# A change to a kernel

A Trainium2 kernel in raw Bass. Each change is traced through the code before it is run; then its result is given, and at the end why.

## The inputs

From the reference program:

~~~python
kernel_name = 'mk_adj_resnorm_d1_adj_r2_06c082'
_drawn_inputs = setup_inputs
def setup_inputs(seed: int=0):
    np.random.seed(seed)
    _w = jnp.asarray
    def _rec_inputs():
        import jax
        import jax.numpy as jnp
        _gk = jax.random.key(seed)
        x = -0.0002928 + 1 * jax.random.normal(jax.random.fold_in(_gk, 1), (8, 2048, 128), jnp.float32)
        _a = jax.random.bernoulli(jax.random.fold_in(_gk, 2), 0.0078125, (8, 2048, 2048))
        _a = jnp.logical_or(_a, jnp.eye(2048, dtype=bool))
        _af = _a.astype(jnp.float32)
        _af = _af * jax.random.uniform(jax.random.fold_in(_gk, 3), (8, 2048, 2048), jnp.float32, 0.05, 1)
        adj = _af
        return (x, adj)
    x, adj = _rec_inputs()
    def _L0_gnn_setup():
        import jax, jax.numpy as jnp
        import numpy as np
        ALPHA = 0.2
        MLP_ALPHA = 0.01
        EPS = 1e-05
        def leaky(x, a):
            return jnp.where(x >= 0, x, a * x)
        key = jax.random.key(seed)
        ks = jax.random.split(key, 12)
        B, N, FIN, FOUT, K = (4, 2048, 128, 128, 64)
        s = 0.05
        return {'h': jax.random.normal(ks[0], (B, N, FIN), jnp.float32), 'adj': jax.random.uniform(ks[1], (B, N, N), jnp.float32), 'W': jax.random.normal(ks[2], (FIN, FOUT), jnp.float32) * s, 'a': jax.random.normal(ks[3], (FOUT, 1), jnp.float32) * s, 'ln_g': jnp.ones((FOUT,), jnp.float32), 'ln_b': jnp.zeros((FOUT,), jnp.float32), 'W1': jax.random.normal(ks[4], (FOUT, FOUT), jnp.float32) * s, 'b1': jnp.zeros((FOUT,), jnp.float32), 'W2': jax.random.normal(ks[5], (FOUT, FOUT), jnp.float32) * s, 'b2': jnp.zeros((FOUT,), jnp.float32), 'W3': jax.random.normal(ks[6], (FOUT, FOUT), jnp.float32) * s, 'b3': jnp.zeros((FOUT,), jnp.float32), 'k': K}
    _L0_gnn_all = _L0_gnn_setup()
    _L0_gnn_in = {k: v for k, v in _L0_gnn_all.items() if k in ('W', 'a', 'ln_g', 'ln_b', 'W1', 'b1', 'W2', 'b2', 'W3', 'b3')}
    del _L0_gnn_all
    return {'x': x, 'adj': adj, 'L0_gnn_W': _L0_gnn_in['W'], 'L0_gnn_a': _L0_gnn_in['a'], 'L0_gnn_ln_g': _L0_gnn_in['ln_g'], 'L0_gnn_ln_b': _L0_gnn_in['ln_b'], 'L0_gnn_W1': _L0_gnn_in['W1'], 'L0_gnn_b1': _L0_gnn_in['b1'], 'L0_gnn_W2': _L0_gnn_in['W2'], 'L0_gnn_b2': _L0_gnn_in['b2'], 'L0_gnn_W3': _L0_gnn_in['W3'], 'L0_gnn_b3': _L0_gnn_in['b3']}
def setup_inputs(seed=0):
    import zlib
    import numpy as np
    out = dict(_drawn_inputs(seed))
    spreads = {'L0_gnn_ln_g': (1.0, 0.2),
     'L0_gnn_ln_b': (0.0, 0.1),
     'L0_gnn_b1': (0.0, 0.1),
     'L0_gnn_b2': (0.0, 0.1),
     'L0_gnn_b3': (0.0, 0.1)}
    factors = {'adj': 6.205, 'L0_gnn_a': 5.857}
    for name, (base, spread) in spreads.items():
        noise = np.random.default_rng([zlib.crc32(name.encode()), seed]).standard_normal(out[name].shape)
        drawn = base * np.exp(spread * noise) if base else spread * noise
        out[name] = jnp.asarray(drawn.astype(out[name].dtype))
    for name, factor in factors.items():
        out[name] = (out[name] * factor).astype(out[name].dtype)
    return out
~~~

## The kernel

This version passes the check below.

~~~python
import concourse.bass as bass
from concourse import mybir
from contextlib import ExitStack
B, N, F, BLK = 8, 2048, 128, 64
P = 128
TG = 4
ROWS = TG * P
GROUPS = B * N // ROWS
GPB = N // ROWS
BG = ROWS // BLK
EPS = 1e-5
SLOPE_E, SLOPE = 0.2, 0.01
FIRST, LAST = -3, GROUPS + 3
LOOP_FROM, LOOP_TO = 5, 29
class Group:
    def __init__(self, i, k):
        self.i, self.k = i, k
    def __add__(self, d):
        return Group(self.i, self.k + d)
    def __sub__(self, d):
        return Group(self.i, self.k - d)
    def real(self):
        return not isinstance(self.i, int) or 0 <= 4 * self.i + self.k < GROUPS
    def ring(self, size):
        return self.k % size
    def batch(self):
        return self.i + self.k // GPB
    def done(self, per=1):
        return self.i * (4 * per) + (self.k + 1) * per
    def dma_done(self, dmas=1):
        return (self.i + self.k // 4 + 1) * (16 * dmas)
def wait(eng, sem, group, per=1):
    if isinstance(group.i, int) and group.done(per) <= 0:
        return
    eng.wait_ge(sem, group.done(per))
def slots(eng, slot, late=0, before=None):
    for n in range(FIRST, LOOP_FROM - late):
        if before and n in before:
            before[n]()
        slot(Group(0, n))
    with eng.Fori(LOOP_FROM // 4, LOOP_TO // 4) as i:
        for k in range(4):
            slot(Group(i, LOOP_FROM % 4 + k - late))
    for n in range(LOOP_TO - late, LAST + 1):
        slot(Group(0, n))
def program(nc, x, adj, W, a, ln_g, ln_b, W1, b1, W2, b2, W3, b3, out):
    f32, bf16 = mybir.dt.float32, mybir.dt.bfloat16
    ALU, ACT, AX = mybir.AluOpType, mybir.ActivationFunctionType, mybir.AxisListType
    ctx = ExitStack()
    with ctx:
        def sb(name, shape, dt=f32):
            return ctx.enter_context(nc.sbuf_tensor(name, shape, dt))
        def ps(name, shape, dt=f32):
            return ctx.enter_context(nc.psum_tensor(name, shape, dt))
        def sem(name):
            return ctx.enter_context(nc.semaphore(name))
        W_sb, W1_sb, W2_sb, W3_sb = (sb(f"{n}_sb", [P, F]) for n in ("W", "W1", "W2", "W3"))
        a_sb, b1_sb, b2_sb = (sb(f"{n}_sb", [P, 1]) for n in ("a", "b1", "b2"))
        g_bc, b_bc, b3_bc = (sb(f"{n}_bc", [P, F]) for n in ("g", "b", "b3"))
        WT = sb("WT", [P, F])
        WW1 = sb("WW1", [P, F])
        W2T, W23 = sb("W2T", [P, F]), sb("W23", [P, F])
        wa_bc = sb("wa_bc", [P, F])
        a_wide = sb("a_wide", [P, P])
        Wc, W3c, b3c = sb("Wc", [P, F]), sb("W3c", [P, F]), sb("b3c", [P, F])
        wmean = sb("wmean", [P, 3])
        ident = sb("ident", [P, P])
        ones_f = sb("ones_f", [P, P])
        ones = sb("ones", [P, P], bf16)
        b3_hi, b3_mid, b3_lo = (sb(f"b3_{n}", [P, F], bf16) for n in ("hi", "mid", "lo"))
        b3_rest, b3_rest2 = sb("b3_rest", [P, F]), sb("b3_rest2", [P, F])
        b3_rows = sb("b3_rows", [P, TG, F], bf16)
        b3_sel = sb("b3_sel", [P, F])
        b3_sel2, b3_sel3, b3_all = sb("b3_sel2", [P, F]), sb("b3_sel3", [P, F]), sb("b3_all", [P, F])
        eps = sb("eps", [P, 1])
        xt = [sb(f"x{i}", [P, TG, F]) for i in range(4)]
        at = [sb(f"adj{i}", [P, TG, BLK]) for i in range(4)]
        xw = [sb(f"xw{i}", [P, TG, F]) for i in range(2)]
        e_x = [sb(f"e_x{i}", [P, TG]) for i in range(2)]
        e_lk = [sb(f"e_lk{i}", [P, TG]) for i in range(2)]
        score = [sb(f"score{i}", [P, TG, BLK]) for i in range(2)]
        smax = [sb(f"smax{i}", [P, TG]) for i in range(2)]
        prob = [sb(f"prob{i}", [P, TG, BLK]) for i in range(2)]
        psum_ = [sb(f"probsum{i}", [P, TG]) for i in range(2)]
        pinv = [sb(f"probinv{i}", [P, TG]) for i in range(2)]
        pT = [sb(f"pT{i}", [P, TG, 2, BLK]) for i in range(2)]
        sx = [sb(f"sx{i}", [P, ROWS]) for i in range(2)]
        y1 = [sb(f"y1_{i}", [P, ROWS]) for i in range(2)]
        y2 = [sb(f"y2_{i}", [P, ROWS]) for i in range(2)]
        up1 = [sb(f"up1_{i}", [P, ROWS]) for i in range(2)]
        b1_up, b2_up = sb("b1_up", [P, 1]), sb("b2_up", [P, 1])
        b1_s, b2_s, b2_all, b2_wide = sb("b1_s", [P, 1]), sb("b2_s", [P, 1]), sb("b2_all", [P, 1]), sb("b2_wide", [P, P])
        junk = sb("junk", [P, 2, TG, F])
        ssq = [sb(f"ssq{i}", [P, TG]) for i in range(2)]
        u = [sb(f"u{i}", [P, TG, F]) for i in range(4)]
        t1 = [sb(f"t{i}", [P, TG, F]) for i in range(2)]
        r = [sb(f"r{i}", [P, TG, F]) for i in range(2)]
        stats = sb("stats", [P, 2, TG, 6])
        mv = [sb(f"mv{i}", [P, TG, 2]) for i in range(2)]
        o = [sb(f"o{i}", [P, TG, F]) for i in range(4)]
        small = lambda n: [[sb(f"{n}{j}{i}", [P, TG]) for i in range(2)] for j in range(2)]
        var, lnv, y0, y0sq, corr, rstd = (small(n) for n in ("var", "lnv", "y0_", "y0sq", "corr", "rstd"))
        nmr = [sb(f"nmr{i}", [P, TG]) for i in range(2)]
        pt_ps = ps("pt_ps", [P, 512])
        sx_ps, y1_ps, y2_ps = ps("sx_ps", [P, 512]), ps("y1_ps", [P, 512]), ps("y2_ps", [P, 512])
        z_ps = [ps(f"z_ps{i}", [P, TG, F]) for i in range(4)]
        wa_loaded = sem("wa_loaded")
        w_loaded = sem("w_loaded")
        const_made = sem("const_made")
        W_turned, W2_turned = sem("W_turned"), sem("W2_turned")
        wa_done, ww1_done = sem("wa_done"), sem("ww1_done")
        b1w2_done, b2w3_done = sem("b1w2_done"), sem("b2w3_done")
        a_wide_made, WT_made, W2T_made = sem("a_wide_made"), sem("WT_made"), sem("W2T_made")
        wa_made = sem("wa_made")
        Wc_made, W3c_made, b1_made, ww1_made = sem("Wc_made"), sem("W3c_made"), sem("b1_made"), sem("ww1_made")
        b2_made, b3_made = sem("b2_made"), sem("b3_made")
        step = sem("step")
        x_loaded = [sem(f"x_loaded{i}") for i in range(4)]
        adj_loaded = [sem(f"adj_loaded{i}") for i in range(4)]
        stored = [sem(f"stored{i}") for i in range(4)]
        xw_made = sem("xw_made")
        e_summed = sem("e_summed")
        e_made = sem("e_made")
        scaled = sem("scaled")
        max_made = sem("max_made")
        shifted = sem("shifted")
        exp_made = sem("exp_made")
        sum_made = sem("sum_made")
        inv_made = sem("inv_made")
        prob_made = sem("prob_made")
        transposed = sem("transposed")
        pT_made = sem("pT_made")
        sx_done = sem("sx_done")
        sx_made = sem("sx_made")
        l1_done = sem("l1_done")
        up1_made = sem("up1_made")
        y1_made = sem("y1_made")
        l2_done = sem("l2_done")
        y2_made = sem("y2_made")
        z_done = sem("z_done")
        ssq_made = sem("ssq_made")
        u_made = sem("u_made")
        t_made = sem("t_made")
        r_made = sem("r_made")
        stats_made = sem("stats_made")
        mv_made = sem("mv_made")
        var_made, ln_made, y0_made, sq_made, corr_made, rstd_made = (
            [sem(f"{n}{j}") for j in range(2)]
            for n in ("var_made", "ln_made", "y0_made", "sq_made", "corr_made", "rstd_made"))
        nmr_made = sem("nmr_made")
        o_made = sem("o_made")
        x_flat = x.rearrange("b n f -> (b n) f")
        out_flat = out.rearrange("b n f -> (b n) f")
        def rows_of(flat, g):
            return bass.AP(tensor=flat.tensor, offset=g.i * (4 * ROWS * F) + g.k * (ROWS * F),
                           ap=[[F, P], [P * F, TG], [1, F]])
        def blocks_of(g, t):
            step = BLK * (N + 1)
            return bass.AP(tensor=adj.tensor, offset=g.batch() * (N * N) + ((g.k % GPB) * BG + t) * step,
                           ap=[[N, BLK], [2 * step, TG], [1, BLK]])
        def wide(v):
            return v[:, :].rearrange("p (s o) -> p s o", o=1).broadcast_to([P, TG, BLK])
        def each_tile(v):
            return v[:, :].rearrange("p (o f) -> p o f", o=1).broadcast_to([P, TG, F])
        block = ctx.enter_context(nc.Block())
        @block.sync
        def _(sync):
            def load(g):
                if not g.real():
                    return
                wait(sync, sx_done, g - 4)
                wait(sync, u_made, g - 4)
                sync.dma_start(xt[g.ring(4)][:, :, :], rows_of(x_flat, g)).then_inc(x_loaded[g.ring(4)], 16)
                wait(sync, scaled, g - 4)
                for t in range(2):
                    sync.dma_start(at[g.ring(4)][BLK * t:BLK * t + BLK, :, :],
                                   blocks_of(g, t)).then_inc(adj_loaded[g.ring(4)], 16)
            def slot(n):
                load(n + 4)
                g = n - 4
                if g.real():
                    wait(sync, o_made, g)
                    sync.dma_start(rows_of(out_flat, g), o[g.ring(4)][:, :, :]).then_inc(stored[g.ring(4)], 16)
            for dst, src in ((W_sb, W), (a_sb, a)):
                sync.dma_start(dst[:, :], src[:, :]).then_inc(wa_loaded, 16)
            load(Group(0, 0))
            column = lambda v: v.rearrange("(p o) -> p o", o=1)
            everywhere = lambda v: v.rearrange("(o f) -> o f", o=1).broadcast_to([P, F])
            for dst, src in ((W3_sb, W3), (b3_bc, everywhere(b3)), (b1_sb, column(b1)), (W1_sb, W1), (W2_sb, W2),
                             (b_bc, everywhere(ln_b)), (b2_sb, column(b2)), (g_bc, everywhere(ln_g))):
                sync.dma_start(dst[:, :], src[:, :]).then_inc(w_loaded, 16)
            slots(sync, slot, late=1)
            for k in range(4):
                sync.wait_ge(stored[k], 16 * (GROUPS // 4))
        @block.gpsimd
        def _(pool):
            pool.memset(ident[:, :], 0.0).then_inc(const_made, 1)
            pool.memset(ones_f[:, :], 1.0).then_inc(const_made, 1)
            pool.wait_ge(const_made, 1)
            pool.affine_select(out=ident[:, :], in_=ident[:, :], compare_op=ALU.not_equal, fill=1.0,
                               base=0, pattern=[[-1, P]], channel_multiplier=1).then_inc(const_made, 1)
            pool.memset(ones[:, :], 1.0).then_inc(const_made, 1)
            pool.memset(eps[:, :], EPS).then_inc(const_made, 1)
            pool.memset(b3_rows[:, :, :], 0.0).then_inc(const_made, 1)
            for i in range(2):
                pool.memset(pT[i][:, :, :, :], 0.0).then_inc(const_made, 1)
            pool.wait_ge(wa_made, 1)
            def slot(n):
                g = n - 4
                if g.real():
                    wait(pool, r_made, g)
                    if not isinstance(g.i, int) or g.k >= 4:
                        pool.wait_ge(stored[g.ring(4)], (g - 4).dma_done())
                g = n + 1
                if g.real():
                    wait(pool, inv_made, g)
                    wait(pool, exp_made, g)
                    pool.tensor_tensor(prob[g.ring(2)][:, :, :], prob[g.ring(2)][:, :, :],
                                       wide(pinv[g.ring(2)]), ALU.mult).then_inc(prob_made, 1)
                g = n + 2
                if g.real():
                    pool.wait_ge(adj_loaded[g.ring(4)], g.dma_done(2))
                    wait(pool, e_made, g)
                    wait(pool, exp_made, g - 2)
                    pool.tensor_tensor(score[g.ring(2)][:, :, :], at[g.ring(4)][:, :, :],
                                       wide(e_lk[g.ring(2)]), ALU.mult).then_inc(scaled, 1)
                g = n + 3
                if g.real():
                    pool.wait_ge(x_loaded[g.ring(4)], g.dma_done())
                    wait(pool, e_summed, g - 2)
                    pool.tensor_tensor(xw[g.ring(2)][:, :, :], xt[g.ring(4)][:, :, :], each_tile(wa_bc),
                                       ALU.mult).then_inc(xw_made, 1)
                g = n + 2
                if g.real():
                    wait(pool, max_made, g)
                    wait(pool, scaled, g)
                    pool.tensor_tensor(score[g.ring(2)][:, :, :], score[g.ring(2)][:, :, :],
                                       wide(smax[g.ring(2)]), ALU.subtract).then_inc(shifted, 1)
                g = n - 4
                if g.real():
                    pool.wait_ge(const_made, 8)
                    wait(pool, rstd_made[1], g)
                    wait(pool, nmr_made, g)
                    for s in range(TG):
                        last = pool.tensor_scalar(o[g.ring(4)][:, s, :], r[g.ring(2)][:, s, :],
                                                  rstd[1][g.ring(2)][:, s:s + 1], nmr[g.ring(2)][:, s:s + 1],
                                                  op0=ALU.mult, op1=ALU.add)
                    last.then_inc(o_made, 1)
            slots(pool, slot)
        @block.vector
        def _(dve):
            V = nc.vector
            steps = 0
            def then(instruction):
                nonlocal steps
                instruction.then_inc(step, 1)
                steps += 1
                dve.wait_ge(step, steps)
            def centre(j, src, dst, made):
                then(V.tensor_reduce(wmean[:, j:j + 1], src[:, :], op=ALU.add, axis=AX.X))
                then(V.tensor_scalar(wmean[:, j:j + 1], wmean[:, j:j + 1], 1.0 / F, None, op0=ALU.mult))
                V.tensor_scalar(dst[:, :], src[:, :], wmean[:, j:j + 1], None, op0=ALU.subtract).then_inc(made, 1)
            dve.wait_ge(wa_loaded, 32)
            dve.wait_ge(const_made, 8)
            V.tensor_scalar(a_wide[:, :], ones_f[:, :], a_sb[:, 0:1], None, op0=ALU.mult).then_inc(a_wide_made, 1)
            dve.wait_ge(W_turned, 1)
            V.tensor_copy(WT[:, :], sx_ps[:, 0:P]).then_inc(WT_made, 1)
            dve.wait_ge(wa_done, 1)
            V.tensor_copy(wa_bc[:, :], y1_ps[:, 0:F]).then_inc(wa_made, 1)
            centre(0, W_sb, Wc, Wc_made)
            def first_layer():
                dve.wait_ge(w_loaded, 16 * 8)
                V.tensor_scalar(b1_s[:, :], b1_sb[:, :], SLOPE, None, op0=ALU.mult).then_inc(b1_made, 1)
                V.tensor_scalar(b1_up[:, :], b1_sb[:, :], 1 - SLOPE, None, op0=ALU.mult).then_inc(b1_made, 1)
                dve.wait_ge(W2_turned, 1)
                V.tensor_copy(W2T[:, :], z_ps[0][:, 0, :]).then_inc(W2T_made, 1)
                dve.wait_ge(ww1_done, 1)
                V.tensor_copy(WW1[:, :], y2_ps[:, 0:F]).then_inc(ww1_made, 1)
                centre(1, W3_sb, W3c, W3c_made)
            def second_layer():
                dve.wait_ge(b1w2_done, 1)
                then(V.tensor_scalar(W23[:, :], z_ps[1][:, 0, :], SLOPE, None, op0=ALU.mult))
                then(V.tensor_tensor(b2_all[:, :], b2_sb[:, :], z_ps[1][:, 1, 0:1], ALU.add))
                then(V.tensor_scalar(b2_s[:, :], b2_all[:, :], SLOPE, None, op0=ALU.mult))
                V.tensor_scalar(b2_up[:, :], b2_all[:, :], 1 - SLOPE, None, op0=ALU.mult).then_inc(b2_made, 1)
                V.tensor_scalar(b2_wide[:, :], ones_f[:, :], b2_s[:, 0:1], None, op0=ALU.mult).then_inc(b2_made, 1)
            def third_layer():
                nonlocal steps
                centre(2, b3_bc, b3c, step)
                steps += 1
                dve.wait_ge(step, steps)
                dve.wait_ge(b2w3_done, 1)
                then(V.tensor_tensor(b3_all[:, :], b3c[:, :], z_ps[0][:, 0, :], ALU.add))
                then(V.tensor_copy(b3_hi[:, :], b3_all[:, :]))
                then(V.tensor_tensor(b3_rest[:, :], b3_all[:, :], b3_hi[:, :], ALU.subtract))
                then(V.tensor_copy(b3_mid[:, :], b3_rest[:, :]))
                then(V.tensor_tensor(b3_rest2[:, :], b3_rest[:, :], b3_mid[:, :], ALU.subtract))
                then(V.tensor_copy(b3_lo[:, :], b3_rest2[:, :]))
                then(V.tensor_scalar(b3_sel[:, :], b3_hi[:, :], ident[:, 0:1], None, op0=ALU.mult))
                then(V.scalar_tensor_tensor(b3_sel2[:, :], b3_mid[:, :], ident[:, 1:2], b3_sel[:, :],
                                            op0=ALU.mult, op1=ALU.add))
                then(V.scalar_tensor_tensor(b3_sel3[:, :], b3_lo[:, :], ident[:, 2:3], b3_sel2[:, :],
                                            op0=ALU.mult, op1=ALU.add))
                V.tensor_copy(b3_rows[:, :, :], each_tile(b3_sel3)).then_inc(b3_made, 1)
            def newton(j, g, step):
                q = g.ring(2)
                if step == 0:
                    wait(dve, y0_made[j], g)
                    V.tensor_tensor(y0sq[j][q][:, :], y0[j][q][:, :], y0[j][q][:, :], ALU.mult).then_inc(sq_made[j], 1)
                elif step == 1:
                    wait(dve, sq_made[j], g)
                    V.scalar_tensor_tensor(corr[j][q][:, :], y0sq[j][q][:, :], -0.5, var[j][q][:, :],
                                           op0=ALU.mult, op1=ALU.mult).then_inc(corr_made[j], 1)
                else:
                    wait(dve, corr_made[j], g)
                    V.scalar_tensor_tensor(rstd[j][q][:, :], corr[j][q][:, :], 1.5, y0[j][q][:, :],
                                           op0=ALU.add, op1=ALU.mult).then_inc(rstd_made[j], 1)
            def slot(n):
                up, front, ahead = n + 1, n + 2, n + 3
                n2, n3, n4 = n - 2, n - 3, n - 4
                if up.real():
                    q = up.ring(2)
                    wait(dve, exp_made, up)
                    V.tensor_reduce(psum_[q][:, :], prob[q][:, :, :], op=ALU.add, axis=AX.X).then_inc(sum_made, 1)
                if up.real():
                    q = up.ring(2)
                    wait(dve, sum_made, up)
                    V.reciprocal(pinv[q][:, :], psum_[q][:, :]).then_inc(inv_made, 1)
                if n.real():
                    dve.wait_ge(x_loaded[n.ring(4)], n.dma_done())
                    wait(dve, r_made, n - 4)
                    V.tensor_tensor(u[n.ring(4)][:, :, :], xt[n.ring(4)][:, :, :], each_tile(b_bc),
                                    ALU.add).then_inc(u_made, 1)
                if n3.real():
                    q = n3.ring(2)
                    wait(dve, rstd_made[0], n3)
                    wait(dve, r_made, n3 - 2)
                    for s in range(TG):
                        last = V.scalar_tensor_tensor(t1[q][:, s, :], z_ps[n3.ring(4)][:, s, :], rstd[0][q][:, s:s + 1],
                                                      g_bc[:, :], op0=ALU.mult, op1=ALU.mult)
                    last.then_inc(t_made, 1)
                if n4.real():
                    newton(1, n4, 0)
                if front.real():
                    q = front.ring(2)
                    wait(dve, scaled, front)
                    wait(dve, shifted, front - 2)
                    V.tensor_reduce(smax[q][:, :], score[q][:, :, :], op=ALU.max, axis=AX.X).then_inc(max_made, 1)
                if n4.real():
                    newton(1, n4, 1)
                if n3.real():
                    q = n3.ring(2)
                    wait(dve, t_made, n3)
                    wait(dve, u_made, n3)
                    wait(dve, o_made, n3 - 2)
                    V.tensor_tensor(r[q][:, :, :], t1[q][:, :, :], u[n3.ring(4)][:, :, :], ALU.add).then_inc(r_made, 1)
                if n4.real():
                    newton(1, n4, 2)
                if n3.real():
                    q = n3.ring(2)
                    wait(dve, r_made, n3)
                    wait(dve, mv_made, n3 - 2)
                    for s in range(TG):
                        last = V.bn_stats(stats[:, q, s, :], r[q][:, s, :])
                    last.then_inc(stats_made, 1)
                if n4.real():
                    q = n4.ring(2)
                    wait(dve, rstd_made[1], n4)
                    V.scalar_tensor_tensor(nmr[q][:, :], mv[q][:, :, 0], -1.0, rstd[1][q][:, :],
                                           op0=ALU.mult, op1=ALU.mult).then_inc(nmr_made, 1)
                if n2.real():
                    q = n2.ring(2)
                    wait(dve, ssq_made, n2, TG)
                    V.tensor_scalar(var[0][q][:, :], ssq[q][:, :], 1.0 / F, EPS, op0=ALU.mult,
                                    op1=ALU.add).then_inc(var_made[0], 1)
                if n.real():
                    q = n.ring(2)
                    wait(dve, up1_made, n)
                    wait(dve, z_done, n - 2)
                    V.scalar_tensor_tensor(y1[q][:, :], y1_ps[:, :], SLOPE, up1[q][:, :],
                                           op0=ALU.mult, op1=ALU.add).then_inc(y1_made, 1)
                if n3.real():
                    q = n3.ring(2)
                    dve.wait_ge(const_made, 8)
                    wait(dve, stats_made, n3)
                    wait(dve, nmr_made, n3 - 2)
                    for s in range(TG):
                        last = V.bn_aggr(mv[q][:, s, :], stats[:, q, s, :])
                    last.then_inc(mv_made, 1)
                if n2.real():
                    newton(0, n2, 0)
                if n3.real():
                    q = n3.ring(2)
                    wait(dve, mv_made, n3)
                    V.tensor_scalar(var[1][q][:, :], mv[q][:, :, 1], EPS, None, op0=ALU.add).then_inc(var_made[1], 1)
                if n2.real():
                    wait(dve, var_made[0], n2)
                    newton(0, n2, 1)
                if n2.real():
                    newton(0, n2, 2)
                if ahead.real():
                    q = ahead.ring(2)
                    wait(dve, e_summed, ahead)
                    wait(dve, scaled, ahead - 2)
                    V.scalar_tensor_tensor(e_lk[q][:, :], e_x[q][:, :], SLOPE_E, e_x[q][:, :],
                                           op0=ALU.mult, op1=ALU.max).then_inc(e_made, 1)
            slots(dve, slot, before={FIRST + 1: first_layer, 0: second_layer, 1: third_layer})
        @block.scalar
        def _(act):
            S = nc.scalar
            act.preload_act_table_set("natural_log_exp_and_others")
            def root(j, g):
                q = g.ring(2)
                wait(act, var_made[j], g)
                S.activation(lnv[j][q][:, :], var[j][q][:, :], ACT.Ln).then_inc(ln_made[j], 1)
            def root_exp(j, g):
                q = g.ring(2)
                wait(act, ln_made[j], g)
                if j == 0:
                    wait(act, rstd_made[j], g - 2)
                S.activation(y0[j][q][:, :], lnv[j][q][:, :], ACT.Exp, scale=-0.5).then_inc(y0_made[j], 1)
            def squares(g, tiles):
                q = g.ring(2)
                wait(act, z_done, g)
                wait(act, var_made[0], g - 2)
                for s in tiles:
                    wait(act, ssq_made, g - 2, TG)
                    S.activation(junk[:, q, s, :], z_ps[g.ring(4)][:, s, :], ACT.Square,
                                 accum_out=ssq[q][:, s:s + 1]).then_inc(ssq_made, 1)
            def slot(n):
                front, up, ahead, prev, n2, n4 = n + 2, n + 1, n + 3, n - 1, n - 2, n - 4
                if n2.real():
                    squares(n2, (0, 1))
                if n4.real():
                    root(1, n4)
                if n4.real():
                    root_exp(1, n4)
                if n.real():
                    q = n.ring(2)
                    wait(act, sx_done, n)
                    wait(act, z_done, n - 2)
                    S.activation(sx[q][:, :], sx_ps[:, :], ACT.Copy).then_inc(sx_made, 1)
                if n2.real():
                    squares(n2, (2, 3))
                    q = n2.ring(2)
                    wait(act, ssq_made, n2, TG)
                    S.activation(lnv[0][q][:, :], ssq[q][:, :], ACT.Ln, scale=1.0 / F, bias=eps[:, 0:1]).then_inc(ln_made[0], 1)
                if prev.real():
                    q = prev.ring(2)
                    wait(act, l2_done, prev)
                    wait(act, z_done, prev - 2)
                    S.activation(y2[q][:, :], y2_ps[:, :], ACT.Relu, bias=b2_up[:, 0:1],
                                 scale=1 - SLOPE).then_inc(y2_made, 1)
                if n.real():
                    q = n.ring(2)
                    wait(act, l1_done, n)
                    wait(act, y1_made, n - 2)
                    S.activation(up1[q][:, :], y1_ps[:, :], ACT.Relu, bias=b1_up[:, 0:1],
                                 scale=1 - SLOPE).then_inc(up1_made, 1)
                if n2.real():
                    root_exp(0, n2)
                if up.real():
                    q = up.ring(2)
                    wait(act, transposed, up)
                    wait(act, sx_done, up - 2)
                    for half in range(2):
                        for t in range(2):
                            last = S.activation(
                                pT[q][BLK * t:BLK * t + BLK, half:TG:2, t, :],
                                pt_ps[BLK * half:BLK * half + BLK, 0:2 * P].rearrange(
                                    "p (h t i) -> p h t i", h=2, t=2)[:, :, t, :], ACT.Copy)
                    last.then_inc(pT_made, 1)
                ahead = n + 3
                if ahead.real():
                    q = ahead.ring(2)
                    wait(act, xw_made, ahead)
                    wait(act, e_made, ahead - 2)
                    for s in range(TG):
                        last = S.activation(xw[q][:, s, :], xw[q][:, s, :], ACT.Identity, accum_out=e_x[q][:, s:s + 1])
                    last.then_inc(e_summed, 1)
                if front.real():
                    q = front.ring(2)
                    wait(act, shifted, front)
                    wait(act, transposed, front - 2)
                    S.activation(prob[q][:, :, :], score[q][:, :, :], ACT.Exp).then_inc(exp_made, 1)
            def eps_made():
                act.wait_ge(const_made, 8)
            def b1_ready():
                act.wait_ge(b1_made, 2)
            def b2_ready():
                act.wait_ge(b2_made, 2)
            slots(act, slot, before={FIRST: eps_made, 0: b1_ready, 1: b2_ready})
        @block.tensor
        def _(pe):
            T = nc.tensor
            pe.wait_ge(wa_loaded, 32)
            pe.wait_ge(const_made, 3)
            T.transpose(sx_ps[:, 0:P], W_sb[:, :], ident[:, :]).then_inc(W_turned, 1)
            pe.wait_ge(a_wide_made, 1)
            pe.wait_ge(WT_made, 1)
            T.matmul(y1_ps[:, 0:F], a_wide[:, :], WT[:, :], start=True, stop=True).then_inc(wa_done, 1)
            pe.wait_ge(w_loaded, 16 * 8)
            T.transpose(z_ps[0][:, 0, :], W2_sb[:, :], ident[:, :]).then_inc(W2_turned, 1)
            T.matmul(y2_ps[:, 0:F], WT[:, :], W1_sb[:, :], start=True, stop=True).then_inc(ww1_done, 1)
            pe.wait_ge(W2T_made, 1)
            pe.wait_ge(W3c_made, 1)
            T.matmul(z_ps[1][:, 0, :], W2T[:, :], W3c[:, :], start=True, stop=True)
            pe.wait_ge(b1_made, 1)
            T.matmul(z_ps[1][:, 1, 0:1], W2_sb[:, :], b1_s[:, :], start=True, stop=True).then_inc(b1w2_done, 1)
            def ww1_ready():
                pe.wait_ge(ww1_made, 1)
            def b2_on_w3():
                pe.wait_ge(b2_made, 2)
                T.matmul(z_ps[0][:, 0, :], b2_wide[:, :], W3c[:, :], start=True, stop=True).then_inc(b2w3_done, 1)
            def layer(out_ps, weights, rhs):
                return T.matmul(out_ps[:, :], weights[:, :], rhs[:, :], start=True, stop=True)
            def slot(n):
                up, prev = n + 1, n - 1
                if n.real():
                    q = n.ring(2)
                    wait(pe, pT_made, n)
                    pe.wait_ge(x_loaded[n.ring(4)], n.dma_done())
                    wait(pe, sx_made, n - 1)
                    for s in range(TG):
                        last = T.matmul(sx_ps[:, s * P:(s + 1) * P], xt[n.ring(4)][:, s, :],
                                        pT[q][:, s, :, :].rearrange("p t i -> p (t i)"), start=True, stop=True)
                    last.then_inc(sx_done, 1)
                if prev.real():
                    wait(pe, y1_made, prev)
                    wait(pe, y2_made, prev - 1)
                    layer(y2_ps, W2_sb, y1[prev.ring(2)]).then_inc(l2_done, 1)
                if prev.real():
                    q = prev.ring(2)
                    if isinstance(n.i, int) and n.k == 1:
                        pe.wait_ge(Wc_made, 1)
                        pe.wait_ge(b3_made, 1)
                    wait(pe, t_made, prev - 4)
                    T.matmul(z_ps[prev.ring(4)][:, :, :].rearrange("p s f -> p (s f)"), ones[:, :],
                             b3_rows[:, :, :].rearrange("p s f -> p (s f)"), start=True, stop=False)
                    for s in range(TG):
                        T.matmul(z_ps[prev.ring(4)][:, s, :], sx[q][:, s * P:(s + 1) * P], Wc[:, :], start=False, stop=False)
                if n.real():
                    wait(pe, sx_made, n)
                    wait(pe, y1_made, n - 1)
                    layer(y1_ps, WW1, sx[n.ring(2)]).then_inc(l1_done, 1)
                if up.real():
                    q = up.ring(2)
                    wait(pe, prob_made, up)
                    wait(pe, pT_made, up - 1)
                    for h in range(2):
                        last = T.transpose(pt_ps[:, h * P:(h + 1) * P],
                                           prob[q][:, 2 * h:2 * h + 2, :].rearrange("p t j -> p (t j)"), ident[:, :])
                    last.then_inc(transposed, 1)
                if prev.real():
                    q = prev.ring(2)
                    for s in range(TG):
                        T.matmul(z_ps[prev.ring(4)][:, s, :], y1[q][:, s * P:(s + 1) * P], W23[:, :], start=False, stop=False)
                    wait(pe, y2_made, prev)
                    for s in range(TG):
                        last = T.matmul(z_ps[prev.ring(4)][:, s, :], y2[q][:, s * P:(s + 1) * P], W3c[:, :], start=False,
                                        stop=s == TG - 1)
                    last.then_inc(z_done, 1)
            slots(pe, slot, before={0: ww1_ready, 1: b2_on_w3})
_NAMES = ["x", "adj"] + ["L0_gnn_" + n for n in ("W", "a", "ln_g", "ln_b", "W1", "b1", "W2", "b2", "W3", "b3")]
def kernel(**inputs):
    import numpy as np
    import concourse.bacc as bacc
    from concourse.bass_utils import run_bass_kernel_spmd
    nc = bacc.Bacc("TRN2", target_bir_lowering=False, num_devices=1)
    arrays, args = {}, []
    for name in _NAMES:
        array = np.ascontiguousarray(inputs[name])
        arrays[f"in_{name}"] = array
        args.append(nc.dram_tensor(f"in_{name}", array.shape, mybir.dt.from_np(array.dtype), kind="ExternalInput").ap())
    args.append(nc.dram_tensor("out", (B, N, F), mybir.dt.float32, kind="ExternalOutput").ap())
    program(nc, *args)
    done = run_bass_kernel_spmd(nc, [arrays], core_ids=[0])
    return done.results[0]["out"]
~~~

## The check

Each version is built for the chip and then run in the instruction-level simulator with its race detector on. The run must end, and the outputs must be finite and agree with the reference within bounds. A version can fail by a data race, a semaphore race, a deadlock, NaN or inf, wrong values, a read of memory that it has not written, or a refusal by the build. The simulator fills memory that was never written with NaN and refuses most reads of bytes that still belong to an earlier tile.

## Change 1, to the kernel above

~~~diff
--- before.py
+++ after.py
@@ -21,6 +21,11 @@
         return Group(self.i, self.k - d)
     def real(self):
         return not isinstance(self.i, int) or 0 <= 4 * self.i + self.k < GROUPS
+    def pair_real(self):
+        return not isinstance(self.i, int) or 0 <= 4 * self.i + self.k <= GROUPS
+    def norms(self):
+        inner = not isinstance(self.i, int)
+        return 0 if inner or self.k < GROUPS else 1, 2 if inner or self.k > 0 else 1
     def ring(self, size):
         return self.k % size
     def batch(self):
@@ -72,7 +77,6 @@
         b3_rows = sb("b3_rows", [P, TG, F], bf16)
         b3_sel = sb("b3_sel", [P, F])
         b3_sel2, b3_sel3, b3_all = sb("b3_sel2", [P, F]), sb("b3_sel3", [P, F]), sb("b3_all", [P, F])
-        eps = sb("eps", [P, 1])
         xt = [sb(f"x{i}", [P, TG, F]) for i in range(4)]
         at = [sb(f"adj{i}", [P, TG, BLK]) for i in range(4)]
         xw = [sb(f"xw{i}", [P, TG, F]) for i in range(2)]
@@ -98,7 +102,7 @@
         stats = sb("stats", [P, 2, TG, 6])
         mv = [sb(f"mv{i}", [P, TG, 2]) for i in range(2)]
         o = [sb(f"o{i}", [P, TG, F]) for i in range(4)]
-        small = lambda n: [[sb(f"{n}{j}{i}", [P, TG]) for i in range(2)] for j in range(2)]
+        small = lambda n: [sb(f"{n}{i}", [P, 2, TG]) for i in range(2)]
         var, lnv, y0, y0sq, corr, rstd = (small(n) for n in ("var", "lnv", "y0_", "y0sq", "corr", "rstd"))
         nmr = [sb(f"nmr{i}", [P, TG]) for i in range(2)]
         pt_ps = ps("pt_ps", [P, 512])
@@ -144,9 +148,9 @@
         r_made = sem("r_made")
         stats_made = sem("stats_made")
         mv_made = sem("mv_made")
-        var_made, ln_made, y0_made, sq_made, corr_made, rstd_made = (
-            [sem(f"{n}{j}") for j in range(2)]
-            for n in ("var_made", "ln_made", "y0_made", "sq_made", "corr_made", "rstd_made"))
+        var_made = [sem(f"var_made{j}") for j in range(2)]
+        ln_made, y0_made, sq_made, corr_made, rstd_made = (
+            sem(n) for n in ("ln_made", "y0_made", "sq_made", "corr_made", "rstd_made"))
         nmr_made = sem("nmr_made")
         o_made = sem("o_made")
         x_flat = x.rearrange("b n f -> (b n) f")
@@ -200,7 +204,6 @@
             pool.affine_select(out=ident[:, :], in_=ident[:, :], compare_op=ALU.not_equal, fill=1.0,
                                base=0, pattern=[[-1, P]], channel_multiplier=1).then_inc(const_made, 1)
             pool.memset(ones[:, :], 1.0).then_inc(const_made, 1)
-            pool.memset(eps[:, :], EPS).then_inc(const_made, 1)
             pool.memset(b3_rows[:, :, :], 0.0).then_inc(const_made, 1)
             for i in range(2):
                 pool.memset(pT[i][:, :, :, :], 0.0).then_inc(const_made, 1)
@@ -238,12 +241,11 @@
                                        wide(smax[g.ring(2)]), ALU.subtract).then_inc(shifted, 1)
                 g = n - 4
                 if g.real():
-                    pool.wait_ge(const_made, 8)
-                    wait(pool, rstd_made[1], g)
+                    pool.wait_ge(const_made, 7)
                     wait(pool, nmr_made, g)
                     for s in range(TG):
                         last = pool.tensor_scalar(o[g.ring(4)][:, s, :], r[g.ring(2)][:, s, :],
-                                                  rstd[1][g.ring(2)][:, s:s + 1], nmr[g.ring(2)][:, s:s + 1],
+                                                  rstd[(g + 1).ring(2)][:, 1, s:s + 1], nmr[g.ring(2)][:, s:s + 1],
                                                   op0=ALU.mult, op1=ALU.add)
                     last.then_inc(o_made, 1)
             slots(pool, slot)
@@ -261,7 +263,7 @@
                 then(V.tensor_scalar(wmean[:, j:j + 1], wmean[:, j:j + 1], 1.0 / F, None, op0=ALU.mult))
                 V.tensor_scalar(dst[:, :], src[:, :], wmean[:, j:j + 1], None, op0=ALU.subtract).then_inc(made, 1)
             dve.wait_ge(wa_loaded, 32)
-            dve.wait_ge(const_made, 8)
+            dve.wait_ge(const_made, 7)
             V.tensor_scalar(a_wide[:, :], ones_f[:, :], a_sb[:, 0:1], None, op0=ALU.mult).then_inc(a_wide_made, 1)
             dve.wait_ge(W_turned, 1)
             V.tensor_copy(WT[:, :], sx_ps[:, 0:P]).then_inc(WT_made, 1)
@@ -302,19 +304,20 @@
                 then(V.scalar_tensor_tensor(b3_sel3[:, :], b3_lo[:, :], ident[:, 2:3], b3_sel2[:, :],
                                             op0=ALU.mult, op1=ALU.add))
                 V.tensor_copy(b3_rows[:, :, :], each_tile(b3_sel3)).then_inc(b3_made, 1)
-            def newton(j, g, step):
+            def newton(g, step):
                 q = g.ring(2)
+                at = slice(*g.norms())
                 if step == 0:
-                    wait(dve, y0_made[j], g)
-                    V.tensor_tensor(y0sq[j][q][:, :], y0[j][q][:, :], y0[j][q][:, :], ALU.mult).then_inc(sq_made[j], 1)
+                    wait(dve, y0_made, g)
+                    V.tensor_tensor(y0sq[q][:, at, :], y0[q][:, at, :], y0[q][:, at, :], ALU.mult).then_inc(sq_made, 1)
                 elif step == 1:
-                    wait(dve, sq_made[j], g)
-                    V.scalar_tensor_tensor(corr[j][q][:, :], y0sq[j][q][:, :], -0.5, var[j][q][:, :],
-                                           op0=ALU.mult, op1=ALU.mult).then_inc(corr_made[j], 1)
+                    wait(dve, sq_made, g)
+                    V.scalar_tensor_tensor(corr[q][:, at, :], y0sq[q][:, at, :], -0.5, var[q][:, at, :],
+                                           op0=ALU.mult, op1=ALU.mult).then_inc(corr_made, 1)
                 else:
-                    wait(dve, corr_made[j], g)
-                    V.scalar_tensor_tensor(rstd[j][q][:, :], corr[j][q][:, :], 1.5, y0[j][q][:, :],
-                                           op0=ALU.add, op1=ALU.mult).then_inc(rstd_made[j], 1)
+                    wait(dve, corr_made, g)
+                    V.scalar_tensor_tensor(rstd[q][:, at, :], corr[q][:, at, :], 1.5, y0[q][:, at, :],
+                                           op0=ALU.add, op1=ALU.mult).then_inc(rstd_made, 1)
             def slot(n):
                 up, front, ahead = n + 1, n + 2, n + 3
                 n2, n3, n4 = n - 2, n - 3, n - 4
@@ -322,40 +325,49 @@
                     q = up.ring(2)
                     wait(dve, exp_made, up)
                     V.tensor_reduce(psum_[q][:, :], prob[q][:, :, :], op=ALU.add, axis=AX.X).then_inc(sum_made, 1)
+                if n3.pair_real():
+                    newton(n3, 0)
                 if up.real():
                     q = up.ring(2)
                     wait(dve, sum_made, up)
                     V.reciprocal(pinv[q][:, :], psum_[q][:, :]).then_inc(inv_made, 1)
+                if n3.pair_real():
+                    newton(n3, 1)
                 if n.real():
                     dve.wait_ge(x_loaded[n.ring(4)], n.dma_done())
                     wait(dve, r_made, n - 4)
                     V.tensor_tensor(u[n.ring(4)][:, :, :], xt[n.ring(4)][:, :, :], each_tile(b_bc),
                                     ALU.add).then_inc(u_made, 1)
-                if n3.real():
-                    q = n3.ring(2)
-                    wait(dve, rstd_made[0], n3)
-                    wait(dve, r_made, n3 - 2)
-                    for s in range(TG):
-                        last = V.scalar_tensor_tensor(t1[q][:, s, :], z_ps[n3.ring(4)][:, s, :], rstd[0][q][:, s:s + 1],
-                                                      g_bc[:, :], op0=ALU.mult, op1=ALU.mult)
-                    last.then_inc(t_made, 1)
-                if n4.real():
-                    newton(1, n4, 0)
+                if n3.pair_real():
+                    newton(n3, 2)
                 if front.real():
                     q = front.ring(2)
                     wait(dve, scaled, front)
                     wait(dve, shifted, front - 2)
                     V.tensor_reduce(smax[q][:, :], score[q][:, :, :], op=ALU.max, axis=AX.X).then_inc(max_made, 1)
+                if n3.real():
+                    q = n3.ring(2)
+                    wait(dve, rstd_made, n3)
+                    wait(dve, r_made, n3 - 2)
+                    for s in range(TG):
+                        last = V.scalar_tensor_tensor(t1[q][:, s, :], z_ps[n3.ring(4)][:, s, :],
+                                                      rstd[q][:, 0, s:s + 1], g_bc[:, :], op0=ALU.mult, op1=ALU.mult)
+                    last.then_inc(t_made, 1)
                 if n4.real():
-                    newton(1, n4, 1)
+                    wait(dve, rstd_made, n3)
+                    V.scalar_tensor_tensor(nmr[n4.ring(2)][:, :], mv[n4.ring(2)][:, :, 0], -1.0, rstd[n3.ring(2)][:, 1, :],
+                                           op0=ALU.mult, op1=ALU.mult).then_inc(nmr_made, 1)
                 if n3.real():
                     q = n3.ring(2)
                     wait(dve, t_made, n3)
                     wait(dve, u_made, n3)
                     wait(dve, o_made, n3 - 2)
                     V.tensor_tensor(r[q][:, :, :], t1[q][:, :, :], u[n3.ring(4)][:, :, :], ALU.add).then_inc(r_made, 1)
-                if n4.real():
-                    newton(1, n4, 2)
+                if n2.real():
+                    q = n2.ring(2)
+                    wait(dve, ssq_made, n2, TG)
+                    V.tensor_scalar(var[q][:, 0, :], ssq[q][:, :], 1.0 / F, EPS, op0=ALU.mult,
+                                    op1=ALU.add).then_inc(var_made[0], 1)
                 if n3.real():
                     q = n3.ring(2)
                     wait(dve, r_made, n3)
@@ -363,62 +375,47 @@
                     for s in range(TG):
                         last = V.bn_stats(stats[:, q, s, :], r[q][:, s, :])
                     last.then_inc(stats_made, 1)
-                if n4.real():
-                    q = n4.ring(2)
-                    wait(dve, rstd_made[1], n4)
-                    V.scalar_tensor_tensor(nmr[q][:, :], mv[q][:, :, 0], -1.0, rstd[1][q][:, :],
-                                           op0=ALU.mult, op1=ALU.mult).then_inc(nmr_made, 1)
-                if n2.real():
-                    q = n2.ring(2)
-                    wait(dve, ssq_made, n2, TG)
-                    V.tensor_scalar(var[0][q][:, :], ssq[q][:, :], 1.0 / F, EPS, op0=ALU.mult,
-                                    op1=ALU.add).then_inc(var_made[0], 1)
+                if ahead.real():
+                    q = ahead.ring(2)
+                    wait(dve, e_summed, ahead)
+                    wait(dve, scaled, ahead - 2)
+                    V.scalar_tensor_tensor(e_lk[q][:, :], e_x[q][:, :], SLOPE_E, e_x[q][:, :],
+                                           op0=ALU.mult, op1=ALU.max).then_inc(e_made, 1)
+                if n3.real():
+                    q = n3.ring(2)
+                    dve.wait_ge(const_made, 7)
+                    wait(dve, stats_made, n3)
+                    wait(dve, nmr_made, n3 - 2)
+                    for s in range(TG):
+                        last = V.bn_aggr(mv[q][:, s, :], stats[:, q, s, :])
+                    last.then_inc(mv_made, 1)
+                if n3.real():
+                    wait(dve, mv_made, n3)
+                    V.tensor_scalar(var[n2.ring(2)][:, 1, :], mv[n3.ring(2)][:, :, 1], EPS, None,
+                                    op0=ALU.add).then_inc(var_made[1], 1)
                 if n.real():
                     q = n.ring(2)
                     wait(dve, up1_made, n)
                     wait(dve, z_done, n - 2)
                     V.scalar_tensor_tensor(y1[q][:, :], y1_ps[:, :], SLOPE, up1[q][:, :],
                                            op0=ALU.mult, op1=ALU.add).then_inc(y1_made, 1)
-                if n3.real():
-                    q = n3.ring(2)
-                    dve.wait_ge(const_made, 8)
-                    wait(dve, stats_made, n3)
-                    wait(dve, nmr_made, n3 - 2)
-                    for s in range(TG):
-                        last = V.bn_aggr(mv[q][:, s, :], stats[:, q, s, :])
-                    last.then_inc(mv_made, 1)
-                if n2.real():
-                    newton(0, n2, 0)
-                if n3.real():
-                    q = n3.ring(2)
-                    wait(dve, mv_made, n3)
-                    V.tensor_scalar(var[1][q][:, :], mv[q][:, :, 1], EPS, None, op0=ALU.add).then_inc(var_made[1], 1)
-                if n2.real():
-                    wait(dve, var_made[0], n2)
-                    newton(0, n2, 1)
-                if n2.real():
-                    newton(0, n2, 2)
-                if ahead.real():
-                    q = ahead.ring(2)
-                    wait(dve, e_summed, ahead)
-                    wait(dve, scaled, ahead - 2)
-                    V.scalar_tensor_tensor(e_lk[q][:, :], e_x[q][:, :], SLOPE_E, e_x[q][:, :],
-                                           op0=ALU.mult, op1=ALU.max).then_inc(e_made, 1)
             slots(dve, slot, before={FIRST + 1: first_layer, 0: second_layer, 1: third_layer})
         @block.scalar
         def _(act):
             S = nc.scalar
             act.preload_act_table_set("natural_log_exp_and_others")
-            def root(j, g):
+            def root(g):
                 q = g.ring(2)
-                wait(act, var_made[j], g)
-                S.activation(lnv[j][q][:, :], var[j][q][:, :], ACT.Ln).then_inc(ln_made[j], 1)
-            def root_exp(j, g):
+                at = slice(*g.norms())
+                wait(act, var_made[1], g - 1)
+                if g.real():
+                    wait(act, var_made[0], g)
+                S.activation(lnv[q][:, at, :], var[q][:, at, :], ACT.Ln).then_inc(ln_made, 1)
+            def root_exp(g):
                 q = g.ring(2)
-                wait(act, ln_made[j], g)
-                if j == 0:
-                    wait(act, rstd_made[j], g - 2)
-                S.activation(y0[j][q][:, :], lnv[j][q][:, :], ACT.Exp, scale=-0.5).then_inc(y0_made[j], 1)
+                at = slice(*g.norms())
+                wait(act, ln_made, g)
+                S.activation(y0[q][:, at, :], lnv[q][:, at, :], ACT.Exp, scale=-0.5).then_inc(y0_made, 1)
             def squares(g, tiles):
                 q = g.ring(2)
                 wait(act, z_done, g)
@@ -428,13 +425,9 @@
                     S.activation(junk[:, q, s, :], z_ps[g.ring(4)][:, s, :], ACT.Square,
                                  accum_out=ssq[q][:, s:s + 1]).then_inc(ssq_made, 1)
             def slot(n):
-                front, up, ahead, prev, n2, n4 = n + 2, n + 1, n + 3, n - 1, n - 2, n - 4
+                front, up, ahead, prev, n2 = n + 2, n + 1, n + 3, n - 1, n - 2
                 if n2.real():
                     squares(n2, (0, 1))
-                if n4.real():
-                    root(1, n4)
-                if n4.real():
-                    root_exp(1, n4)
                 if n.real():
                     q = n.ring(2)
                     wait(act, sx_done, n)
@@ -442,9 +435,6 @@
                     S.activation(sx[q][:, :], sx_ps[:, :], ACT.Copy).then_inc(sx_made, 1)
                 if n2.real():
                     squares(n2, (2, 3))
-                    q = n2.ring(2)
-                    wait(act, ssq_made, n2, TG)
-                    S.activation(lnv[0][q][:, :], ssq[q][:, :], ACT.Ln, scale=1.0 / F, bias=eps[:, 0:1]).then_inc(ln_made[0], 1)
                 if prev.real():
                     q = prev.ring(2)
                     wait(act, l2_done, prev)
@@ -457,8 +447,6 @@
                     wait(act, y1_made, n - 2)
                     S.activation(up1[q][:, :], y1_ps[:, :], ACT.Relu, bias=b1_up[:, 0:1],
                                  scale=1 - SLOPE).then_inc(up1_made, 1)
-                if n2.real():
-                    root_exp(0, n2)
                 if up.real():
                     q = up.ring(2)
                     wait(act, transposed, up)
@@ -470,7 +458,8 @@
                                 pt_ps[BLK * half:BLK * half + BLK, 0:2 * P].rearrange(
                                     "p (h t i) -> p h t i", h=2, t=2)[:, :, t, :], ACT.Copy)
                     last.then_inc(pT_made, 1)
-                ahead = n + 3
+                if n2.pair_real():
+                    root(n2)
                 if ahead.real():
                     q = ahead.ring(2)
                     wait(act, xw_made, ahead)
@@ -478,18 +467,18 @@
                     for s in range(TG):
                         last = S.activation(xw[q][:, s, :], xw[q][:, s, :], ACT.Identity, accum_out=e_x[q][:, s:s + 1])
                     last.then_inc(e_summed, 1)
+                if n2.pair_real():
+                    root_exp(n2)
                 if front.real():
                     q = front.ring(2)
                     wait(act, shifted, front)
                     wait(act, transposed, front - 2)
                     S.activation(prob[q][:, :, :], score[q][:, :, :], ACT.Exp).then_inc(exp_made, 1)
-            def eps_made():
-                act.wait_ge(const_made, 8)
             def b1_ready():
                 act.wait_ge(b1_made, 2)
             def b2_ready():
                 act.wait_ge(b2_made, 2)
-            slots(act, slot, before={FIRST: eps_made, 0: b1_ready, 1: b2_ready})
+            slots(act, slot, before={0: b1_ready, 1: b2_ready})
         @block.tensor
         def _(pe):
             T = nc.tensor
~~~

### Trace

1. The hunks in order.
 - `Group`: adds `pair_real()` (0..32 admitted) and `norms()` (index range 0:1, 0:2 or 1:2).
 - Buffers: `eps` is removed. `var`, `lnv`, `y0`, `y0sq`, `corr`, `rstd` become two tiles `[P, 2, TG]` each; index 0 is the first norm of group g, index 1 the second norm of g-1.
 - Semaphores: `ln_made`, `y0_made`, `sq_made`, `corr_made`, `rstd_made` become single; `var_made` stays a pair.
 - Pool: one memset goes; `const_made` threshold 8 becomes 7; the `rstd_made[1]` wait goes; `o` reads `rstd[(g + 1).ring(2)][:, 1, ...]`.
 - DVE: `newton(g, step)` runs three times per slot on `n3`; `t1`, `nmr`, `var`, `e_lk`, `bn_aggr` and `y1` change places.
 - ACT: `root(n2)` after the `pT` copies, `root_exp(n2)` after the `xw` sums; the Ln over `ssq` and the `eps_made` hook go.

2. Constants. `GROUPS` = 16384/512 = 32, slots run -3..35, with the loop covering 5..28. `const_made` increments: `ident`, `ones_f`, `affine_select`, `ones`, `b3_rows`, two `pT` memsets, which make 7. The threshold 7 matches. PE's wait for 3 still covers the `affine_select`, since `eps` came later.

3. Does losing `eps_made` leave ACT's first `pT` write unordered with the pool memsets? ACT waits `transposed` for group 0; PE waits `prob_made`; pool issues that only after `pool.wait_ge(wa_made, 1)`; DVE makes `wa_bc` only after `dve.wait_ge(const_made, 7)`. The chain orders the memsets first.

4. Ranges at the ends. Pair 0: `k > 0` is false, so 0:1; `var[0][:, 1, :]`, still unwritten, is not read. Pair 1 takes 0:2, with index 1 written by `n3` = 0 at slot 3 into `var[n2.ring(2)]`, n2 = 1, ring 1. Pair 32: `k < GROUPS` is false, so 1:2; at slot 34 `n3` = 31 writes `var[0][:, 1, :]`. Newton on pair 32 is in slot 35, and `nmr` for group 31 waits `rstd_made` >= 33, the total of pairs 0..32. Counts and bytes agree. In the loop `norms()` gives 0:2 for pairs 2..26, as required.

5. Overwrites. `root_exp` lost its `rstd_made` wait for g-2: may Exp overwrite `y0` while step 2 of pair g-2 reads it? `root(g)` waits `var_made`, which DVE raises in slot g+2; in slot g+1 DVE passed `wait(dve, rstd_made, n3)` with n3 = g-2 before `t1`. Step 2 had completed.
 For `rstd`: step 2 of pair g, slot g+3, overwrites what pool's `o` of group g-3 reads. In slot g+2 the `r` step has n3 = g-1 and waits `o_made` for g-3. For g = 32 that is slot 34 waiting for group 29. Ordered.
 For `nmr[n4]`, the earlier slot's `wait(dve, o_made, n3 - 2)` names exactly n4-2, so pool has finished with it.

6. Pool's removed `rstd_made[1]` wait: pool waits `nmr_made` for g, and DVE raised that after `wait(dve, rstd_made, n3)` with n3 = g+1. The visibility is carried through.

7. PSUM: `z_ps` of group g is rewritten after `t_made` of g; `t1` needs `rstd_made`, which goes back through Ln and `var_made[0]` to all four `ssq_made` increments. Both readers of the bank are done first. `ssq` is guarded by `wait(act, var_made[0], g - 2)`, and DVE is now its only reader.

8. Operands: `var[q][:, 0, :]` and `ssq[q][:, :]` are both `[P, TG]`; the `at` slices give `[P, 1 or 2, TG]` on every operand; the scalars are fp32 `[P, 1]`. The local name `at` hides the adjacency list only inside `newton`, `root` and `root_exp`, which do not use that list. Space barely alters.

9. Now the order of waits across engines. ACT slot n, in issue order: squares(n2), sx(n), squares(n2), y2(n-1), up1(n), pT(n+1), `root(n2)`, the `xw` sums of n+3 (`e_summed`), `root_exp(n2)`, Exp of n+2.
 DVE slot n: sum(n+1), newton 0, reciprocal, newton 1, u, newton 2, max(n+2), t1(n3), nmr(n4), r(n3), var index 0 (n2), stats(n3), `e_lk`(n+3), bn_aggr(n3), var index 1 (n3), y1(n).

10. Question: can `root(n2)` be satisfied in slot n? It holds `wait(act, var_made[1], g - 1)` with g = n2, so g-1 = n-3 = n3. That increment is raised by DVE in the same slot n, by `V.tensor_scalar(var[n2.ring(2)][:, 1, :], ...).then_inc(var_made[1], 1)`. Ahead of it on DVE stands `wait(dve, e_summed, ahead)` for group n+3. The only increment of `e_summed` for n+3 is in ACT slot n, after `root(n2)`. Each side waits on the other.

11. With numbers. Slots -3..1: `n2` is not pair-real, so ACT's `root` is absent and `e_summed` rises freely to 5 (groups 0..4). Slot 2: `root` of group 0 waits `var_made[1]` for group -1, skipped by `done(per) <= 0`, and `var_made[0]` >= 1. On DVE the index-0 write of group 0 precedes `e_lk`(5), so it is raised; ACT then sums group 5 and `e_summed` becomes 6. No block yet.
 Slot 3: ACT's `root(1)` waits `var_made[1]` >= 1. DVE has `n3` = 0 for the first time; before its bn_aggr and index-1 write, it must pass `wait(dve, e_summed, ahead)` with ahead = 6, i.e. `e_summed` >= 7. ACT has raised 6, and the seventh comes after `root(1)` in its stream. `var_made[1]` is 0.

12. Could anything run past either wait? The Trainium skill describes the ScalarE and VectorE queues as strict FIFO, and each engine follows its own instruction stream, so a blocked wait holds what is behind it. No other engine raises `e_summed` or `var_made[1]`. Timing has no part in this: the counts 6 and 0 are fixed by program order.

13. Could an earlier wait stop DVE before slot 3? In slot 2, newton has no pair (n3 = -1), max(4) needs pool slot 2, and y1(2) needs ACT's up1(2), issued before its `root(0)`. Slot 3's newton of pair 0 needs `y0_made` >= 1 from ACT slot 2, after the `xw` sums of group 5. These are met.

14. Weighing. Ranges, counts, overwrites and the lost waits close. The placement of `e_lk` ahead of the index-1 variance on DVE, against `root` ahead of the `xw` sums on ACT, forms a cycle in slot 3 on every schedule. The forecast is that ACT and DVE stop there for ever and the other engines run dry behind them.

Verdict before the run: it deadlocks (chance of passing: 3 in 100).

### Result

The version deadlocked.

~~~text
DeadlockException: Deadlock detected!
simulate(): machine quiescent with 5 timeline(s) still parked — deadlock:
  Core 0: DVE waits for ACT, ACT waits for DVE.
  The program has branches, so an instruction said to be still to come may never run.
  Core 0: DVE is stuck at I-696 (EventSemaphore, just before kernel.py:382): e_summed (Sem133) is 6 and must be >= 7. ACT I-1383 (Activation, kernel.py:468) would add 1, but comes 6 instructions after I-1376, where ACT is stuck; 5 more instructions would add to it.
  Core 0: ACT is stuck at I-1376 (EventSemaphore, just before kernel.py:413): var_made1 (Sem159) is 0 and must be >= 1. DVE I-705 (TensorScalarPtr, kernel.py:394) would add 1, but comes 7 instructions after I-696, where DVE is stuck; 11 more instructions would add to it.
  Core 0: SP is stuck at I-2214 (FusedRegOps, just before kernel.py:177): u_made (Sem153) is 4 and must be >= 5. DVE I-719 (TensorTensor, kernel.py:339) would add 1, but comes 15 instructions after I-696, where DVE is stuck; 7 more instructions would add to it.
  Core 0: PE is stuck at I-1901 (EventSemaphore, just before kernel.py:505): y1_made (Sem148) is 3 and must be >= 4. DVE I-708 (TensorScalarPtr, kernel.py:400) would add 1, but comes 9 instructions after I-696, where DVE is stuck; 8 more instructions would add to it.
  Core 0: PL is stuck at I-330 (EventSemaphore, just before kernel.py:221): inv_made (Sem140) is 5 and must be >= 6. DVE I-714 (Reciprocal, kernel.py:333) would add 1, but comes 12 instructions after I-696, where DVE is stuck; 6 more instructions would add to it.
~~~

## Trying a fix

Steps 10 and 11 found it: DVE parks at `e_summed` 6, needing 7; ACT parks at `var_made1` 0, needing 1. SP, PE and PL wait on DVE's later `u_made`, `y1_made`, `inv_made`. Repair: `e_lk` follows the index-1 variance, at slot end as before; merged `root` stays.

~~~diff
--- before.py
+++ after.py
@@ -376,10 +376,4 @@
                         last = V.bn_stats(stats[:, q, s, :], r[q][:, s, :])
                     last.then_inc(stats_made, 1)
-                if ahead.real():
-                    q = ahead.ring(2)
-                    wait(dve, e_summed, ahead)
-                    wait(dve, scaled, ahead - 2)
-                    V.scalar_tensor_tensor(e_lk[q][:, :], e_x[q][:, :], SLOPE_E, e_x[q][:, :],
-                                           op0=ALU.mult, op1=ALU.max).then_inc(e_made, 1)
                 if n3.real():
                     q = n3.ring(2)
@@ -400,4 +394,10 @@
                     V.scalar_tensor_tensor(y1[q][:, :], y1_ps[:, :], SLOPE, up1[q][:, :],
                                            op0=ALU.mult, op1=ALU.add).then_inc(y1_made, 1)
+                if ahead.real():
+                    q = ahead.ring(2)
+                    wait(dve, e_summed, ahead)
+                    wait(dve, scaled, ahead - 2)
+                    V.scalar_tensor_tensor(e_lk[q][:, :], e_x[q][:, :], SLOPE_E, e_x[q][:, :],
+                                           op0=ALU.mult, op1=ALU.max).then_inc(e_made, 1)
             slots(dve, slot, before={FIRST + 1: first_layer, 0: second_layer, 1: third_layer})
         @block.scalar
~~~

DVE now raises `var_made[1]` before it asks for `e_summed`, so `root` passes and the sums follow. `y1` needs only `up1`, which ACT issues before `root`; pool needs `e_made` of that group one slot later. No count or buffer changes. The remaining risk is a race between merged `var`, `y0` or `rstd` tiles that the deadlock hid; `y0_made` and `var_made` appear to order them, so a pass is likely. Chance of passing: 90 in 100.

The patched version passed the check.

The pass confirms that the cycle is gone and that the merged pairs run without a reported race or wrong values in the simulator (the patched version was not run on a chip). The patch cures the fault. It gives up only the earlier place of `e_lk` in the DVE slot. The forecast's "`y1` needs only `up1`" left out `wait(dve, z_done, n - 2)`; PE raises that count in slot n-1, ahead of the `l1_done` that `up1` of group n waits for, so it adds no cycle. Moving `root(n2)` behind the `xw` sums on ACT would also open the cycle; no run tested that.

## Why change 1 failed

The deciding rule is in the code: two in-order streams each wait for an increment that stands behind the other's wait. In the passing kernel `root(1, n4)` needed a variance from DVE's previous slot, and `e_lk` came last on DVE. The Trainium skill's hang page lists an unsatisfiable set of semaphore waits as a cause of hangs, so a chip would hang too (not run).

The trace in hindsight. Steps 9 to 11 decided it: the two issue orders set side by side, then counted. Step 12 rightly rests the in-order claim on the Trainium skill's strict FIFO statement.

The patched version differs from the failing one only in the place of `e_lk`. It keeps the pair ranges, the dropped `rstd_made` waits, the merged tiles and the missing `eps`.

To carry over. When work is moved within hand-ordered engine streams, list the waits and increments of every engine involved, within a slot and across neighbouring slots, and check that no wait stands ahead of an increment that another engine needs, directly or through further engines, before that wait can be supplied.
